# A change to a kernel

A Trainium2 kernel in raw Bass. Each change is traced through the code before it is run; then its result is given, and at the end why.

## The inputs

From the reference program:

~~~python
kernel_name = 'mk_dlrm_tower_d1_rec_r8_059f27'
~~~

The reference program's inputs, by name, type and shape:

~~~text
dense_ctx: float32 [2048, 16]
ids: int32 [2048, 26]
tbl_0: float32 [12500, 32]
tbl_1: float32 [1000, 32]
tbl_2: float32 [1250, 32]
tbl_3: float32 [1250, 32]
tbl_4: float32 [1250, 32]
tbl_5: float32 [1000, 32]
tbl_6: float32 [12500, 32]
tbl_7: float32 [1250, 32]
tbl_8: float32 [12500, 32]
tbl_9: float32 [1250, 32]
tbl_10: float32 [12500, 32]
tbl_11: float32 [12500, 32]
tbl_12: float32 [12500, 32]
tbl_13: float32 [125000, 32]
tbl_14: float32 [12500, 32]
tbl_15: float32 [125000, 32]
tbl_16: float32 [1000, 32]
tbl_17: float32 [12500, 32]
tbl_18: float32 [125000, 32]
tbl_19: float32 [12500, 32]
tbl_20: float32 [125000, 32]
tbl_21: float32 [1250, 32]
tbl_22: float32 [1250, 32]
tbl_23: float32 [125000, 32]
tbl_24: float32 [1250, 32]
tbl_25: float32 [1250, 32]
W_top1: float32 [272, 512]
b_top1: float32 [512]
W_top2: float32 [512, 256]
b_top2: float32 [256]
W_top3: float32 [256, 1]
L0_rec_W1: float32 [128, 26, 26]
L0_rec_b1: float32 [128]
L0_rec_W2: float32 [128, 128, 26]
L0_rec_b2: float32 [128]
~~~

## The kernel

This version passes the check below.

~~~python
from contextlib import ExitStack
import concourse.bass as bass
from concourse import mybir
F32 = mybir.dt.float32
I32 = mybir.dt.int32
U32 = mybir.dt.uint32
ALU = mybir.AluOpType
ACT = mybir.ActivationFunctionType
P = 128
F = 26
K = 32
Q4 = P // K
NB = 2048
BLK = 2 * P
BLOCKS = NB // BLK
OCT = 4
H = 128
D1, D2, DC = 512, 256, 16
NA, NX = 13, 5
NY = NA - 2
J0 = NY
def triangle(lo, hi):
    return [(l, l + 1, l, hi) for l in range(lo, hi)]
SEG_A = [(0, NX, NX, NY), (NY, NA, 0, NY), (NY, NY + 1, NY, NA), (NY + 1, NA, NY + 1, NA)]
SEG_XY = triangle(0, NX) + triangle(NX, NY)
SEG_B = triangle(NA, F)
def place(segs, c):
    out = []
    for s in segs:
        out.append((c,) + s)
        c += (s[1] - s[0]) * (s[3] - s[2])
    return out, c
PA, C_XY = place(SEG_A, F)
PXY, C_B = place(SEG_XY, C_XY)
PB, NQ = place(SEG_B, C_B)
R0 = C_B
R1 = NQ - C_XY
N0 = F - J0 + 1
N1 = F + 1
GJ = 9
S_J0, S_U, S_G0, S_J1 = 0, F - J0, F - J0 + 1, F - J0 + 2
S_G1, S_AB = S_J1 + F, S_J1 + F + 1
NS = S_AB + 2
V1W = F * F + 2
def weight_scale(np):
    pair = {}
    for c, l0, l1, m0, m1 in PA + PXY + PB:
        for l in range(l0, l1):
            for m in range(m0, m1):
                pair[c + (l - l0) * (m1 - m0) + m - m0] = (min(l, m), max(l, m))
    w = np.zeros((P, NS), np.float32)
    times = {1: 6, 2: 2, 3: 1}
    for r in range(F, R0):
        l, m = pair[r]
        w[r, S_G0] = 0.5 if l == m else 1.0
        for j in range(max(J0, m), F):
            w[r, S_J0 + j - J0] = 1.0 / times[len({l, m, j})]
    w[:F, S_U] = 1.0
    for r in range(R1):
        l, m = pair[C_XY + r]
        if l >= NA:
            w[r, S_G1] = 0.5 if l == m else 1.0
        for j in range(F):
            own = (j < NA or j >= m) if l >= NA else (j < NY and (j >= m or j < NX <= l))
            if own:
                w[r, S_J1 + j] = 1.0 / times[len({l, m, j})]
    w[:GJ * NA, S_AB] = 1.0
    w[:(F - NA - GJ) * NA, S_AB + 1] = 1.0
    return w
def dlrm_program(nc, ids, tables, dense_t, w1, w2t, b1, b2, wt1, bt1, wt2, bt2, wt3, scale, ident, out):
    with ExitStack() as ctx:
        def sb(name, shape, dt=F32):
            return ctx.enter_context(nc.sbuf_tensor(name + "_sb", shape, dt))
        def sem(name):
            return ctx.enter_context(nc.semaphore(name))
        bank = ctx.enter_context(nc.psum_tensor("bank", [P, 8, 512], F32))
        shared = sb("shared", [P, max(F * V1W, (N0 + N1) * BLK + NS * H)])
        V1 = shared[:, 0:F * V1W].rearrange("p (j x) -> p j x", x=V1W)
        V1p = V1[:, :, 0:F * F].rearrange("p j (l m) -> p j l m", m=F)
        T0 = shared[:, 0:N0 * BLK].rearrange("p (j b) -> p j b", b=BLK)
        T1 = shared[:, N0 * BLK:(N0 + N1) * BLK].rearrange("p (j b) -> p j b", b=BLK)
        V = shared[:, (N0 + N1) * BLK:(N0 + N1) * BLK + NS * H].rearrange("p (s h) -> p s h", h=H)
        Qb = [sb(f"products{u}", [P, max(NQ * K, NS * P)]) for u in range(2)]
        Q = [q[:, 0:NQ * K].rearrange("p (c b) -> p c b", b=K) for q in Qb]
        SP = Qb[1][:, 0:NS * P].rearrange("p (s r) -> p s r", r=P)
        BD = [sb(f"blockdiag{u}", [P, K, Q4, N1]) for u in range(2)]
        E = [sb(f"embedding{u}", [P, F * K]) for u in range(2)]
        idx_all = sb("idx_all", [P, NB // P, F], I32)
        idx = [sb(f"idx{u}", [P, F], I32) for u in range(2)]
        GA = sb("gram_ab", [P, 2, BLK])
        w1_sb = sb("w1", [P, F, F])
        w1s = sb("w1_sym", [P, V1W])
        w2_sb = sb("w2", [P, F, H])
        scale_sb = sb("scale", [P, NS])
        ident_sb = sb("ident", [P, P])
        b_sb = sb("cin_bias", [P, 2])
        bk_sb = sb("cin_bias_k", [P, 2])
        dense_sb = sb("dense", [DC, NB])
        wt1_sb = sb("w_top1", [P, 2, D1])
        wt1d_sb = sb("w_top1_dense", [DC, D1])
        bt1_sb = sb("b_top1", [P, D1 // P])
        wt2_sb = sb("w_top2", [P, D1 // P, D2])
        bt2_sb = sb("b_top2", [P, D2 // P])
        wt3_sb = sb("w_top3", [P, D2 // P])
        z_sb = sb("z", [P, 2, BLK])
        h1_sb = sb("h1", [P, D1 // P, BLK])
        h2_sb = sb("h2", [P, D2 // P, BLK])
        y_sb = sb("y", [1, BLK])
        s_ids = sem("ids_loaded")
        s_wload = sem("cin_weights_loaded")
        s_tload = sem("top_weights_loaded")
        s_zero = sem("zeroed")
        s_w1s = sem("w1_sym_ready")
        s_v1 = sem("v1_products_ready")
        s_v1a = sem("v1_copied_by_act")
        s_v1d = sem("v1_copied_by_dve")
        s_add = sem("weight_sums_step")
        s_vt = sem("weights_transposed")
        s_v = sem("weights_scaled")
        s_bk = sem("cin_bias_ready")
        s_idx = [sem(f"tile_indices_copied{u}") for u in range(2)]
        s_emb = [sem(f"embeddings_gathered{u}") for u in range(2)]
        s_et = [sem(f"embeddings_transposed{u}") for u in range(2)]
        s_q = [sem(f"products_ready{u}") for u in range(2)]
        s_bd = [sem(f"blockdiag_ready{u}") for u in range(2)]
        s_p0 = sem("octet_rows0_ready")
        s_p1 = [sem(f"octet_rows1_ready{u}") for u in range(2)]
        s_e0 = [sem(f"rows0_copied{r}") for r in range(2)]
        s_e1 = [sem(f"rows1_copied{r}") for r in range(2)]
        s_gab = sem("gram_ab_moved")
        s_z = sem("z_ready")
        s_za = sem("z1_copied_by_act")
        s_zd = sem("z2_copied_by_dve")
        s_h1 = sem("h1_ready")
        s_h1a = sem("h1_copied_by_act")
        s_h1d = sem("h1_copied_by_dve")
        s_h2 = sem("h2_ready")
        s_h2a = sem("h2_copied_by_act")
        s_h2d = sem("h2_copied_by_dve")
        s_y = sem("y_ready")
        s_yd = sem("y_copied_by_dve")
        s_out = sem("y_stored")
        GATHERED = 16 * F
        W_LOADS = 16 * 7
        T_LOADS = 16 * 7
        QUADS = -(-NS // 4)
        block = ctx.enter_context(nc.Block())
        @block.sync
        def _(sp):
            sp.dma_start(idx_all[:], ids.rearrange("(t p) f -> p t f", p=P)).then_inc(s_ids, 16)
            for dst, src in ((w1_sb[:], w1), (w2_sb[:], w2t), (scale_sb[:], scale), (ident_sb[:], ident),
                             (w1s[:, F * F:F * F + 1], b1), (b_sb[:, 0:1], b1), (b_sb[:, 1:2], b2)):
                sp.dma_start(dst, src).then_inc(s_wload, 16)
            for dst, src in ((dense_sb[:], dense_t),
                             (wt1_sb[:], wt1[0:2 * H].rearrange("(c p) n -> p c n", p=P)),
                             (wt1d_sb[:], wt1[2 * H:2 * H + DC]),
                             (wt2_sb[:], wt2.rearrange("(c p) n -> p c n", p=P)),
                             (bt1_sb[:], bt1), (bt2_sb[:], bt2), (wt3_sb[:], wt3)):
                sp.dma_start(dst, src).then_inc(s_tload, 16)
            with sp.Fori(0, BLOCKS) as g:
                for r in range(2):
                    sp.wait_ge(s_e0[r], OCT * (g + 1))
                sp.wait_ge(s_z, g)
                for n in range(F - NA):
                    r = n % GJ * NA
                    sp.dma_start(GA[r:r + NA, n // GJ, :], T0[0:NA, NA - J0 + n, :]).then_inc(s_gab, 16)
                sp.wait_ge(s_yd, g + 1)
                sp.dma_start(out.rearrange("(g b) o -> g o b", b=BLK)[g], y_sb[:]).then_inc(s_out, 16)
            sp.wait_ge(s_out, 16 * BLOCKS)
        @block.gpsimd
        def _(pool):
            pool.wait_ge(s_ids, 16)
            with pool.Fori(0, BLOCKS) as g:
                for u in range(2):
                    pool.wait_ge(s_emb[u], GATHERED * g)
                    pool.tensor_copy(idx[u][:], idx_all[:, 2 * g + u, :]).then_inc(s_idx[u], 1)
                    pool.wait_ge(s_idx[u], g + 1)
                    pool.wait_ge(s_et[u], g)
                    pool.nop(nofuse=True)
                    for f in range(F):
                        pool.indirect_dma_start(
                            out=E[u][:, f * K:(f + 1) * K], out_offset=None, in_=tables[f],
                            in_offset=bass.IndirectOffsetOnAxis(ap=idx[u][:, f:f + 1].bitcast(U32), axis=0),
                        ).then_inc(s_emb[u], 16)
        @block.tensor
        def _(pe):
            pe.wait_ge(s_wload, W_LOADS)
            pe.wait_ge(s_w1s, 1)
            half = V1W // 2
            for j in range(F):
                if j >= 4:
                    pe.wait_ge((s_v1a, s_v1d)[j % 2], (j - 4) // 2 + 1)
                b = j % 4 * 2
                for n in range(2):
                    mm = pe.matmul(bank[:, b + n, 0:half], w2_sb[:, j, :], w1s[:, n * half:(n + 1) * half],
                                   start=True, stop=True)
                mm.then_inc(s_v1, 1)
            pe.wait_ge(s_v1a, F // 2)
            pe.wait_ge(s_v1d, F // 2)
            pe.wait_ge(s_add, 4)
            for i in range(QUADS):
                if i >= 8:
                    pe.wait_ge(s_v, i - 7)
                for s in range(4 * i, min(4 * i + 4, NS)):
                    mm = pe.transpose(bank[:, i % 8, s % 4 * H:(s % 4 + 1) * H], SP[:, s, :], ident_sb[:])
                mm.then_inc(s_vt, 1)
            pe.wait_ge(s_v, QUADS)
            pe.wait_ge(s_tload, T_LOADS)
            with pe.Fori(0, BLOCKS) as g:
                for u in range(2):
                    pe.wait_ge(s_q[u], g + 1)
                    pe.wait_ge(s_bd[u], g + 1)
                    for o in range(OCT):
                        r = o % 2
                        pe.wait_ge(s_e0[r], OCT * g + 2 * u + o // 2)
                        for b in range(8):
                            mm = pe.matmul(bank[0:R0, r, b * Q4 * N0:(b + 1) * Q4 * N0],
                                           Q[u][:, 0:R0, 8 * o + b], BD[u][:, 8 * o + b, :, J0:N1],
                                           start=True, stop=True)
                        mm.then_inc(s_p0, 1)
                        pe.wait_ge(s_e1[r], OCT * g + 2 * u + o // 2)
                        for b in range(8):
                            mm = pe.matmul(bank[0:R1, 2 + 2 * r + b // 4, b % 4 * Q4 * N1:(b % 4 + 1) * Q4 * N1],
                                           Q[u][:, C_XY:NQ, 8 * o + b], BD[u][:, 8 * o + b, :, :],
                                           start=True, stop=True)
                        mm.then_inc(s_p1[u], 1)
                for r in range(2):
                    pe.wait_ge(s_e0[r], OCT * (g + 1))
                    pe.wait_ge(s_e1[r], OCT * (g + 1))
                for s in range(N0):
                    pe.matmul(bank[:, 6, 0:BLK], V[0:R0, S_J0 + s, :], T0[0:R0, s, :], start=(s == 0), stop=False)
                for s in range(F):
                    pe.matmul(bank[:, 6, 0:BLK], V[0:R1, S_J1 + s, :], T1[0:R1, s, :], start=False, stop=(s == F - 1))
                pe.matmul(bank[:, 7, 0:BLK], V[0:R0, S_G0, :], T0[0:R0, N0 - 1, :], start=True, stop=False)
                pe.matmul(bank[:, 7, 0:BLK], V[0:R1, S_G1, :], T1[0:R1, N1 - 1, :], start=False, stop=False)
                pe.wait_ge(s_gab, 16 * (F - NA) * (g + 1))
                for c, rows in enumerate((GJ * NA, (F - NA - GJ) * NA)):
                    mm = pe.matmul(bank[:, 7, 0:BLK], V[0:rows, S_AB + c, :], GA[0:rows, c, :],
                                   start=False, stop=(c == 1))
                mm.then_inc(s_z, 1)
                pe.wait_ge(s_za, g + 1)
                pe.wait_ge(s_zd, g + 1)
                for c in range(D1 // P):
                    n = slice(c * P, (c + 1) * P)
                    pe.matmul(bank[:, 2 + c, 0:BLK], wt1d_sb[:, n], dense_sb[:, bass.ds(g * BLK, BLK)],
                              start=True, stop=False)
                    pe.matmul(bank[:, 2 + c, 0:BLK], wt1_sb[:, 0, n], z_sb[:, 0, :], start=False, stop=False)
                    pe.matmul(bank[:, 2 + c, 0:BLK], wt1_sb[:, 1, n], z_sb[:, 1, :],
                              start=False, stop=True).then_inc(s_h1, 1)
                pe.wait_ge(s_h1a, 2 * (g + 1))
                pe.wait_ge(s_h1d, 2 * (g + 1))
                for c in range(D2 // P):
                    for k in range(D1 // P):
                        mm = pe.matmul(bank[:, c, 0:BLK], wt2_sb[:, k, c * P:(c + 1) * P], h1_sb[:, k, :],
                                       start=(k == 0), stop=(k == D1 // P - 1))
                    mm.then_inc(s_h2, 1)
                pe.wait_ge(s_h2a, g + 1)
                pe.wait_ge(s_h2d, g + 1)
                for k in range(D2 // P):
                    mm = pe.matmul(bank[0:1, 6, 0:BLK], wt3_sb[:, k:k + 1], h2_sb[:, k, :],
                                   start=(k == 0), stop=(k == D2 // P - 1))
                mm.then_inc(s_y, 1)
        @block.scalar
        def _(act):
            for j in range(0, F, 2):
                act.wait_ge(s_v1, j + 1)
                b = j % 4 * 2
                act.activation(V1[:, j, :].rearrange("p (n x) -> p n x", n=2), bank[:, b:b + 2, 0:V1W // 2],
                               ACT.Copy).then_inc(s_v1a, 1)
            act.wait_ge(s_zero, 1)
            act.wait_ge(s_add, 4)
            T0o = T0.rearrange("p j (u q o b) -> p u o j q b", u=2, q=Q4, o=OCT)
            T1o = T1.rearrange("p j (u q o k b) -> p u o k j q b", u=2, q=Q4, o=OCT, k=2)
            with act.Fori(0, BLOCKS) as g:
                act.wait_ge(s_z, g)
                for u in range(2):
                    act.wait_ge(s_et[u], g + 1)
                    act.wait_ge(s_p1[u], OCT * g)
                    for q in range(Q4):
                        rows = slice(q * K, (q + 1) * K)
                        ins = act.activation(BD[u][rows, :, q, 0:F],
                                             Q[u][rows, 0:F, :].rearrange("p i b -> p b i"), ACT.Copy)
                    ins.then_inc(s_bd[u], 1)
                    for o in range(OCT):
                        r = o % 2
                        n = 2 * OCT * g + OCT * u + o
                        act.wait_ge(s_p0, n + 1)
                        act.activation(T0o[0:R0, u, o],
                                       bank[0:R0, r, :].rearrange("p (b q j) -> p j q b", b=8, q=Q4),
                                       ACT.Copy).then_inc(s_e0[r], 1)
                        act.wait_ge(s_p1[u], OCT * g + o + 1)
                        for k in range(2):
                            ins = act.activation(
                                T1o[0:R1, u, o, k],
                                bank[0:R1, 2 + 2 * r + k, 0:4 * Q4 * N1].rearrange("p (b q j) -> p j q b", b=4, q=Q4),
                                ACT.Copy)
                        ins.then_inc(s_e1[r], 1)
                act.wait_ge(s_bk, 1)
                act.wait_ge(s_z, g + 1)
                act.activation(z_sb[:, 0, :], bank[:, 7, 0:BLK], ACT.Identity, bias=bk_sb[:, 0:1]).then_inc(s_za, 1)
                for c in (0, 2):
                    act.wait_ge(s_h1, 4 * g + c + 1)
                    act.activation(h1_sb[:, c, :], bank[:, 2 + c, 0:BLK], ACT.Relu,
                                   bias=bt1_sb[:, c:c + 1]).then_inc(s_h1a, 1)
                act.wait_ge(s_h2, 2 * g + 1)
                act.activation(h2_sb[:, 0, :], bank[:, 0, 0:BLK], ACT.Relu,
                               bias=bt2_sb[:, 0:1]).then_inc(s_h2a, 1)
        @block.vector
        def _(dve):
            dve.memset(w1s[:, F * F + 1:V1W], 0.0)
            dve.wait_ge(s_wload, W_LOADS)
            dve.tensor_tensor(w1s[:, 0:F * F].rearrange("p (l m) -> p l m", m=F), w1_sb[:],
                              w1_sb[:].rearrange("p l m -> p m l"), ALU.add).then_inc(s_w1s, 1)
            dve.tensor_scalar(bk_sb[:], b_sb[:], float(K), None, ALU.mult).then_inc(s_bk, 1)
            for u in range(2):
                dve.memset(BD[u][:], 0.0)
            dve.memset(SP, 0.0).then_inc(s_add, 1)
            dve.wait_ge(s_add, 1)
            for u in range(2):
                for q in range(Q4):
                    ins = dve.memset(BD[u][q * K:(q + 1) * K, :, q, F:N1], 1.0)
            ins.then_inc(s_zero, 1)
            for j in range(1, F, 2):
                dve.wait_ge(s_v1, j + 1)
                b = j % 4 * 2
                dve.tensor_copy(V1[:, j, :].rearrange("p (n x) -> p n x", n=2),
                                bank[:, b:b + 2, 0:V1W // 2]).then_inc(s_v1d, 1)
            dve.wait_ge(s_v1a, F // 2)
            dve.wait_ge(s_v1d, F // 2)
            sums = [(S_J0, J0, F, 0, PA + PXY), (S_J1, 0, NY, C_XY, PXY), (S_J1, 0, F, C_XY, PB)]
            def target(s0, j0, j1, c0, seg):
                c, l0, l1, m0, m1 = seg
                n = (l1 - l0) * (m1 - m0)
                return SP[:, s0:s0 + j1 - j0, c - c0:c - c0 + n].rearrange("p j (l m) -> p j l m", l=l1 - l0)
            for s0, j0, j1, c0, segs in sums:
                for seg in segs:
                    c, l0, l1, m0, m1 = seg
                    ins = dve.tensor_tensor(target(s0, j0, j1, c0, seg), V1p[:, j0:j1, l0:l1, m0:m1],
                                            V1p[:, m0:m1, l0:l1, j0:j1].rearrange("p m l j -> p j l m"), ALU.add)
            ins.then_inc(s_add, 1)
            dve.wait_ge(s_add, 2)
            for s0, j0, j1, c0, segs in sums:
                for seg in segs:
                    c, l0, l1, m0, m1 = seg
                    ins = dve.tensor_tensor(target(s0, j0, j1, c0, seg), target(s0, j0, j1, c0, seg),
                                            V1p[:, l0:l1, m0:m1, j0:j1].rearrange("p l m j -> p j l m"), ALU.add)
            ins.then_inc(s_add, 1)
            w1p = w1s[:, 0:F * F].rearrange("p (l m) -> p l m", m=F)
            dve.tensor_copy(SP[:, S_U, 0:F], V1[:, :, F * F])
            for s, c0, segs in ((S_G0, 0, PA + PXY), (S_G1, C_XY, PB)):
                for c, l0, l1, m0, m1 in segs:
                    n = (l1 - l0) * (m1 - m0)
                    dve.tensor_copy(SP[:, s, c - c0:c - c0 + n].rearrange("p (l m) -> p l m", l=l1 - l0),
                                    w1p[:, l0:l1, m0:m1])
            for c, (ja, jb) in enumerate(((NA, NA + GJ), (NA + GJ, F))):
                ins = dve.tensor_copy(SP[:, S_AB + c, 0:(jb - ja) * NA].rearrange("p (j i) -> p j i", i=NA),
                                      w1p[:, ja:jb, 0:NA])
            ins.then_inc(s_add, 1)
            for i in range(QUADS):
                n = min(4, NS - 4 * i)
                dve.wait_ge(s_vt, i + 1)
                dve.tensor_tensor(V[:, 4 * i:4 * i + n, :],
                                  bank[:, i % 8, 0:n * H].rearrange("p (s h) -> p s h", h=H),
                                  scale_sb[:, 4 * i:4 * i + n].unsqueeze(2).broadcast_to([P, n, H]),
                                  ALU.mult).then_inc(s_v, 1)
            with dve.Fori(0, BLOCKS) as g:
                for u in range(2):
                    dve.wait_ge(s_emb[u], GATHERED * (g + 1))
                    dve.wait_ge(s_p1[u], OCT * g)
                    dve.transpose(Q[u][:, 0:F, :].rearrange("p i b -> p (i b)"), E[u][:]).then_inc(s_et[u], 1)
                    dve.wait_ge(s_et[u], g + 1)
                    for c, l0, l1, m0, m1 in PA + PXY + PB:
                        L, M = l1 - l0, m1 - m0
                        ins = dve.tensor_tensor(
                            Q[u][:, c:c + L * M, :].rearrange("p (l m) b -> p l m b", l=L),
                            Q[u][:, l0:l1, :].unsqueeze(2).broadcast_to([P, L, M, K]),
                            Q[u][:, m0:m1, :].unsqueeze(1).broadcast_to([P, L, M, K]), ALU.mult)
                    ins.then_inc(s_q[u], 1)
                dve.wait_ge(s_z, g + 1)
                dve.tensor_scalar(z_sb[:, 1, :], bank[:, 6, 0:BLK], bk_sb[:, 1:2], None, ALU.add).then_inc(s_zd, 1)
                for c in (1, 3):
                    dve.wait_ge(s_h1, 4 * g + c + 1)
                    dve.tensor_scalar(h1_sb[:, c, :], bank[:, 2 + c, 0:BLK], bt1_sb[:, c:c + 1], 0.0,
                                      ALU.add, ALU.max).then_inc(s_h1d, 1)
                dve.wait_ge(s_h2, 2 * g + 2)
                dve.tensor_scalar(h2_sb[:, 1, :], bank[:, 1, 0:BLK], bt2_sb[:, 1:2], 0.0,
                                  ALU.add, ALU.max).then_inc(s_h2d, 1)
                dve.wait_ge(s_y, g + 1)
                dve.wait_ge(s_out, 16 * g)
                dve.tensor_copy(y_sb[:], bank[0:1, 6, 0:BLK]).then_inc(s_yd, 1)
def kernel(**inputs):
    import numpy as np
    import concourse.bacc as bacc
    from concourse import mybir
    from concourse.bass_utils import run_bass_kernel_spmd as run
    nc = bacc.Bacc("TRN2", target_bir_lowering=False, num_devices=1)
    arrays = {}
    def given(name, a):
        arrays[name] = np.ascontiguousarray(a)
        return nc.dram_tensor(name, arrays[name].shape, mybir.dt.from_np(arrays[name].dtype),
                              kind="ExternalInput").ap()
    args = [
        given("ids", inputs["ids"]),
        [given(f"tbl_{f}", inputs[f"tbl_{f}"]) for f in range(F)],
        given("dense_t", np.asarray(inputs["dense_ctx"]).T),
        given("w1", inputs["L0_rec_W1"]),
        given("w2t", np.asarray(inputs["L0_rec_W2"]).transpose(1, 2, 0)),
        given("b1", np.asarray(inputs["L0_rec_b1"]).reshape(H, 1)),
        given("b2", np.asarray(inputs["L0_rec_b2"]).reshape(H, 1)),
        given("w_top1_in", inputs["W_top1"]),
        given("b_top1_in", np.asarray(inputs["b_top1"]).reshape(D1 // P, P).T),
        given("w_top2_in", inputs["W_top2"]),
        given("b_top2_in", np.asarray(inputs["b_top2"]).reshape(D2 // P, P).T),
        given("w_top3_in", np.asarray(inputs["W_top3"]).reshape(D2 // P, P).T),
        given("weight_scale", weight_scale(np)),
        given("identity", np.eye(P, dtype=np.float32)),
    ]
    out = nc.dram_tensor("y_out", (NB, 1), F32, kind="ExternalOutput").ap()
    dlrm_program(nc, *args, out)
    return run(nc, [arrays], core_ids=[0]).results[0]["y_out"]
~~~

## The check

Each version is built for the chip and then run in the instruction-level simulator with its race detector on. The run must end, and the outputs must be finite and agree with the reference within bounds. A version can fail by a data race, a semaphore race, a deadlock, NaN or inf, wrong values, a read of memory that it has not written, or a refusal by the build. The simulator fills memory that was never written with NaN and refuses most reads of bytes that still belong to an earlier tile.

## Change 1, to the kernel above

~~~diff
--- before.py
+++ after.py
@@ -95,7 +95,9 @@
         ident_sb = sb("ident", [P, P])
         b_sb = sb("cin_bias", [P, 2])
         bk_sb = sb("cin_bias_k", [P, 2])
-        dense_sb = sb("dense", [DC, NB])
+        dense_y = sb("dense_and_y", [K + 1, NB])
+        dense_sb = dense_y[0:DC, :]
+        y_sb = dense_y[K:K + 1, :]
         wt1_sb = sb("w_top1", [P, 2, D1])
         wt1d_sb = sb("w_top1_dense", [DC, D1])
         bt1_sb = sb("b_top1", [P, D1 // P])
@@ -105,7 +107,6 @@
         z_sb = sb("z", [P, 2, BLK])
         h1_sb = sb("h1", [P, D1 // P, BLK])
         h2_sb = sb("h2", [P, D2 // P, BLK])
-        y_sb = sb("y", [1, BLK])
         s_ids = sem("ids_loaded")
         s_wload = sem("cin_weights_loaded")
         s_tload = sem("top_weights_loaded")
@@ -140,6 +141,7 @@
         s_y = sem("y_ready")
         s_yd = sem("y_copied_by_dve")
         s_out = sem("y_stored")
+        FREE = 1
         GATHERED = 16 * F
         W_LOADS = 16 * 7
         T_LOADS = 16 * 7
@@ -151,7 +153,7 @@
             for dst, src in ((w1_sb[:], w1), (w2_sb[:], w2t), (scale_sb[:], scale), (ident_sb[:], ident),
                              (w1s[:, F * F:F * F + 1], b1), (b_sb[:, 0:1], b1), (b_sb[:, 1:2], b2)):
                 sp.dma_start(dst, src).then_inc(s_wload, 16)
-            for dst, src in ((dense_sb[:], dense_t),
+            for dst, src in ((dense_sb, dense_t),
                              (wt1_sb[:], wt1[0:2 * H].rearrange("(c p) n -> p c n", p=P)),
                              (wt1d_sb[:], wt1[2 * H:2 * H + DC]),
                              (wt2_sb[:], wt2.rearrange("(c p) n -> p c n", p=P)),
@@ -159,23 +161,22 @@
                 sp.dma_start(dst, src).then_inc(s_tload, 16)
             with sp.Fori(0, BLOCKS) as g:
                 for r in range(2):
-                    sp.wait_ge(s_e0[r], OCT * (g + 1))
-                sp.wait_ge(s_z, g)
+                    sp.wait_ge(s_e0[r], OCT * (g + 1) + FREE)
+                sp.wait_ge(s_z, g + FREE)
                 for n in range(F - NA):
                     r = n % GJ * NA
                     sp.dma_start(GA[r:r + NA, n // GJ, :], T0[0:NA, NA - J0 + n, :]).then_inc(s_gab, 16)
-                sp.wait_ge(s_yd, g + 1)
-                sp.dma_start(out.rearrange("(g b) o -> g o b", b=BLK)[g], y_sb[:]).then_inc(s_out, 16)
-            sp.wait_ge(s_out, 16 * BLOCKS)
+            sp.wait_ge(s_yd, BLOCKS)
+            sp.dma_start(out.rearrange("b o -> o b"), y_sb).then_inc(s_out, 16)
+            sp.wait_ge(s_out, 16)
         @block.gpsimd
         def _(pool):
             pool.wait_ge(s_ids, 16)
             with pool.Fori(0, BLOCKS) as g:
                 for u in range(2):
-                    pool.wait_ge(s_emb[u], GATHERED * g)
+                    pool.wait_ge(s_et[u], g + FREE)
                     pool.tensor_copy(idx[u][:], idx_all[:, 2 * g + u, :]).then_inc(s_idx[u], 1)
                     pool.wait_ge(s_idx[u], g + 1)
-                    pool.wait_ge(s_et[u], g)
                     pool.nop(nofuse=True)
                     for f in range(F):
                         pool.indirect_dma_start(
@@ -206,27 +207,30 @@
                 mm.then_inc(s_vt, 1)
             pe.wait_ge(s_v, QUADS)
             pe.wait_ge(s_tload, T_LOADS)
+            pe.sem_inc(s_z, FREE)
+            for u in range(2):
+                pe.sem_inc(s_p1[u], FREE)
             with pe.Fori(0, BLOCKS) as g:
                 for u in range(2):
                     pe.wait_ge(s_q[u], g + 1)
                     pe.wait_ge(s_bd[u], g + 1)
                     for o in range(OCT):
                         r = o % 2
-                        pe.wait_ge(s_e0[r], OCT * g + 2 * u + o // 2)
+                        pe.wait_ge(s_e0[r], OCT * g + 2 * u + o // 2 + FREE)
                         for b in range(8):
                             mm = pe.matmul(bank[0:R0, r, b * Q4 * N0:(b + 1) * Q4 * N0],
                                            Q[u][:, 0:R0, 8 * o + b], BD[u][:, 8 * o + b, :, J0:N1],
                                            start=True, stop=True)
                         mm.then_inc(s_p0, 1)
-                        pe.wait_ge(s_e1[r], OCT * g + 2 * u + o // 2)
+                        pe.wait_ge(s_e1[r], OCT * g + 2 * u + o // 2 + FREE)
                         for b in range(8):
                             mm = pe.matmul(bank[0:R1, 2 + 2 * r + b // 4, b % 4 * Q4 * N1:(b % 4 + 1) * Q4 * N1],
                                            Q[u][:, C_XY:NQ, 8 * o + b], BD[u][:, 8 * o + b, :, :],
                                            start=True, stop=True)
                         mm.then_inc(s_p1[u], 1)
                 for r in range(2):
-                    pe.wait_ge(s_e0[r], OCT * (g + 1))
-                    pe.wait_ge(s_e1[r], OCT * (g + 1))
+                    pe.wait_ge(s_e0[r], OCT * (g + 1) + FREE)
+                    pe.wait_ge(s_e1[r], OCT * (g + 1) + FREE)
                 for s in range(N0):
                     pe.matmul(bank[:, 6, 0:BLK], V[0:R0, S_J0 + s, :], T0[0:R0, s, :], start=(s == 0), stop=False)
                 for s in range(F):
@@ -271,11 +275,14 @@
             act.wait_ge(s_add, 4)
             T0o = T0.rearrange("p j (u q o b) -> p u o j q b", u=2, q=Q4, o=OCT)
             T1o = T1.rearrange("p j (u q o k b) -> p u o k j q b", u=2, q=Q4, o=OCT, k=2)
+            for r in range(2):
+                act.sem_inc(s_e0[r], FREE)
+                act.sem_inc(s_e1[r], FREE)
             with act.Fori(0, BLOCKS) as g:
-                act.wait_ge(s_z, g)
+                act.wait_ge(s_z, g + FREE)
                 for u in range(2):
-                    act.wait_ge(s_et[u], g + 1)
-                    act.wait_ge(s_p1[u], OCT * g)
+                    act.wait_ge(s_et[u], g + 1 + FREE)
+                    act.wait_ge(s_p1[u], OCT * g + FREE)
                     for q in range(Q4):
                         rows = slice(q * K, (q + 1) * K)
                         ins = act.activation(BD[u][rows, :, q, 0:F],
@@ -288,7 +295,7 @@
                         act.activation(T0o[0:R0, u, o],
                                        bank[0:R0, r, :].rearrange("p (b q j) -> p j q b", b=8, q=Q4),
                                        ACT.Copy).then_inc(s_e0[r], 1)
-                        act.wait_ge(s_p1[u], OCT * g + o + 1)
+                        act.wait_ge(s_p1[u], OCT * g + o + 1 + FREE)
                         for k in range(2):
                             ins = act.activation(
                                 T1o[0:R1, u, o, k],
@@ -296,7 +303,7 @@
                                 ACT.Copy)
                         ins.then_inc(s_e1[r], 1)
                 act.wait_ge(s_bk, 1)
-                act.wait_ge(s_z, g + 1)
+                act.wait_ge(s_z, g + 1 + FREE)
                 act.activation(z_sb[:, 0, :], bank[:, 7, 0:BLK], ACT.Identity, bias=bk_sb[:, 0:1]).then_inc(s_za, 1)
                 for c in (0, 2):
                     act.wait_ge(s_h1, 4 * g + c + 1)
@@ -307,6 +314,8 @@
                                bias=bt2_sb[:, 0:1]).then_inc(s_h2a, 1)
         @block.vector
         def _(dve):
+            for u in range(2):
+                dve.sem_inc(s_et[u], FREE)
             dve.memset(w1s[:, F * F + 1:V1W], 0.0)
             dve.wait_ge(s_wload, W_LOADS)
             dve.tensor_tensor(w1s[:, 0:F * F].rearrange("p (l m) -> p l m", m=F), w1_sb[:],
@@ -366,9 +375,9 @@
             with dve.Fori(0, BLOCKS) as g:
                 for u in range(2):
                     dve.wait_ge(s_emb[u], GATHERED * (g + 1))
-                    dve.wait_ge(s_p1[u], OCT * g)
+                    dve.wait_ge(s_p1[u], OCT * g + FREE)
                     dve.transpose(Q[u][:, 0:F, :].rearrange("p i b -> p (i b)"), E[u][:]).then_inc(s_et[u], 1)
-                    dve.wait_ge(s_et[u], g + 1)
+                    dve.wait_ge(s_et[u], g + 1 + FREE)
                     for c, l0, l1, m0, m1 in PA + PXY + PB:
                         L, M = l1 - l0, m1 - m0
                         ins = dve.tensor_tensor(
@@ -376,7 +385,7 @@
                             Q[u][:, l0:l1, :].unsqueeze(2).broadcast_to([P, L, M, K]),
                             Q[u][:, m0:m1, :].unsqueeze(1).broadcast_to([P, L, M, K]), ALU.mult)
                     ins.then_inc(s_q[u], 1)
-                dve.wait_ge(s_z, g + 1)
+                dve.wait_ge(s_z, g + 1 + FREE)
                 dve.tensor_scalar(z_sb[:, 1, :], bank[:, 6, 0:BLK], bk_sb[:, 1:2], None, ALU.add).then_inc(s_zd, 1)
                 for c in (1, 3):
                     dve.wait_ge(s_h1, 4 * g + c + 1)
@@ -386,8 +395,7 @@
                 dve.tensor_scalar(h2_sb[:, 1, :], bank[:, 1, 0:BLK], bt2_sb[:, 1:2], 0.0,
                                   ALU.add, ALU.max).then_inc(s_h2d, 1)
                 dve.wait_ge(s_y, g + 1)
-                dve.wait_ge(s_out, 16 * g)
-                dve.tensor_copy(y_sb[:], bank[0:1, 6, 0:BLK]).then_inc(s_yd, 1)
+                dve.tensor_copy(y_sb[:, bass.ds(g * BLK, BLK)], bank[0:1, 6, 0:BLK]).then_inc(s_yd, 1)
 def kernel(**inputs):
     import numpy as np
     import concourse.bacc as bacc
~~~

### Trace

**Step 1. The hunks in order.**
- `dense_sb` and `y_sb` become views of one tensor `dense_y [33, 2048]`: partitions 0..15 and partition 32. The old `y_sb [1, BLK]` goes.
- `FREE = 1` is added.
- The dense load takes `dense_sb` without `[:]`.
- SP: `s_e0` and `s_z` waits gain FREE; the per-block store becomes one store after the loop.
- Pool: `wait_ge(s_emb[u], GATHERED * g)` is removed, and the `s_et[u]` wait moves ahead of the index copy with FREE.
- PE: `sem_inc` on `s_z` and `s_p1[0..1]`; `s_e0`/`s_e1` waits gain FREE.
- ACT: `sem_inc` on `s_e0[0..1]` and `s_e1[0..1]`; `s_z`, `s_et`, `s_p1` waits gain FREE.
- DVE: `sem_inc` on `s_et[0..1]`; `s_p1`, `s_et`, `s_z` waits gain FREE; the `s_out` wait goes; the y copy writes column slice g.

**Step 2. Is every wait on a shifted semaphore shifted?** The five families are:
- `s_z`: SP `g + FREE`, ACT `g + FREE` and `g + 1 + FREE`, DVE `g + 1 + FREE`.
- `s_p1`: ACT `OCT * g + FREE` and `OCT * g + o + 1 + FREE`, DVE `OCT * g + FREE`.
- `s_et`: Pool `g + FREE`, ACT and DVE `g + 1 + FREE`.
- `s_e0`: SP once, PE twice.
- `s_e1`: PE twice.

That is all the uses in the listing. `s_p0`, `s_q`, `s_bd`, `s_gab` and `s_yd` receive no additional increment; the first four keep their thresholds, and `s_yd` is now waited for once, at `BLOCKS`. No wait is left one too low.

**Step 3. Values by hand.** `s_e0[r]` gets two increments per u, thus 4 per block.
- At g=0, u=0, o=0 PE wants 0+0+0+1 = 1, met by ACT's `sem_inc`. At o=2 it wants 2, hence the first copy from that bank.
- At g=3, u=1, o=3, r=1 it wants 12+2+1+1 = 16; earlier copies number 12+2+1 = 15, plus FREE is 16.
- At g=7, the end wait is 32+1 = 33, and 32 copies plus FREE give it.
- `s_p1[u]` gets 4 per block: ACT at g=7, o=3 wants 28+3+1+1 = 33, again the right matmul.
- `s_et[u]` at g=7: DVE wants 9, from eight transposes plus FREE.

The arithmetic matches the old gating exactly.

**Step 4. Can the opening increments deadlock?** DVE increments `s_et` first of all, so Pool starts at g=0 after the ids load. ACT increments `s_e0`/`s_e1` after its V1 copies and `s_add` 4; `s_add` 4 comes from DVE after `s_v1a`, already past, and `s_v1d`. PE increments `s_z` and `s_p1` after `s_v` QUADS and `s_tload`. DVE issues all of the `s_v` work before its loop, where the first `s_p1 >= 1` wait stands. ACT's first `s_z >= 1` wait follows its own `sem_inc` lines, so PE finds `s_e0` at 1. SP issued every load before its loop. There is no cycle.

**Step 5. Could a later increment meet a threshold meant for the opening one?** If a `sem_inc` and a completion increment were unordered, a wait at 1 could be ambiguous.
- The first `s_p1` matmul increment needs `s_q >= 1`, which DVE raises only after its `s_p1 >= 1` wait, met by the `sem_inc` alone.
- The first transpose on `s_et` needs `s_emb`, from Pool after `s_et >= 1`.
- The first `s_e0`/`s_e1` copy needs a PE matmul that follows PE's wait at 1 on that semaphore.
- The first `s_z` matmul needs `s_bd` from ACT, behind ACT's wait at 1, and `s_gab` from SP, behind SP's.

Each family is causally ordered. The Trainium skill's PSUM page warns that an increment on a sequencer instruction is no completion signal. Does any consumer use these as one? DVE overwriting SP (Q[1]) is covered by its `s_vt` waits; T0 over V1 by ACT's `s_add` 4, whose DVE readers have finished; the V1 banks by `s_v1a`, `s_v1d` and `s_v`; BD by `s_zero`. None relies on the opening increment for finished work.

**Step 6. The removed Pool wait on `s_emb`.** At g=1 Pool overwrites `idx[u]`, which 26 gathers of g=0 read. Pool now waits `s_et[u] >= 2`. The second increment is transpose 0's, issued after `dve.wait_ge(s_emb[u], GATHERED * (g + 1))` = 416 = 26·16, the full sum. So all gathers have landed, and E[u] has been read too. Gathers of g=1 cannot add to `s_emb` before DVE's wait at 416 has passed. At g=7 the wait is 8, transpose 6. Covered.

**Step 7. Removed SP waits inside the loop.** SP no longer stops on `s_yd`. At g=1 it needs `s_e0[r] >= 9` and `s_z >= 2`. The latter is block 0's last GA matmul, so GA is free, and PE has passed its `s_gab >= 208` wait. T0 rows 0..12 are read after both residues' copies, which is all of T0. ACT rewrites T0 only after `s_z`, which follows `s_gab`. These waits carry the protection without `s_yd`.

**Step 8. The y path.** DVE copies `bank[0:1, 6, 0:256]` to partition 32, columns 256g..256g+255. Columns 0..2047 are covered over g=0..7 with no repeat, so `s_out` is not required for reuse. Is the partition change legal? The start is at a quadrant; the skill's VectorE rule judges input and output quadrants separately and merely holds the instruction. One PSUM fp32 input and an fp32 SBUF output are allowed. The slice is of an AP with `bass.ds`, as `dense_sb` is now too. PE reads only partitions 0..15 of `dense_y`, DVE writes only 32: no shared bytes. Partitions 16..31 stay unread.

The final store waits `s_yd >= 8`, all eight copies, then sends `[1, 2048]` to `out` viewed `"b o -> o b"`, also `[1, 2048]` in row order. `s_out >= 16` is the full count.

**Step 9. Bank 6 after losing the `s_out` wait.** PE's next z group overwrites bank 6 behind `s_q` of block g+1, raised by DVE products issued after the y copy on DVE's strict FIFO queue. Removing `s_out` moves neither instruction, and DVE's intermediate wait on its transpose stands between them. `y_ready` still gates the read. Space falls: `dense_y` takes 8192 bytes per partition where the old pair took 9216.

**Step 10. Weighing.** No fault is found. The riskiest new access is the Pool overwrite of `idx[u]`, closed by `pool.wait_ge(s_et[u], g + FREE)` through DVE's full `s_emb` wait. What remains is whether the builder accepts `sem_inc` and the sliced views, where no printed rule objects. The forecast is a pass.

Verdict before the run: it passes the check (chance of passing: 85 in 100).

### Result

The version passed the check.

## Why change 1 passed

A near version was refused by the build:

~~~text
AssertionError: ran out of SBUF while allocating tensor y_sb (dt.float32[1, 2048]); need 8192B, have 4544B (base=224800, top=229344)
  line 426, in kernel: dlrm_program(nc, *args, out)
  line 108, in dlrm_program: y_sb = sb("y", [1, NB])
  line 73, in sb: return ctx.enter_context(nc.sbuf_tensor(name + "_sb", shape, dt))
~~~

From that version to this one:

~~~diff
--- before.py
+++ after.py
@@ -96,5 +96,7 @@
         b_sb = sb("cin_bias", [P, 2])
         bk_sb = sb("cin_bias_k", [P, 2])
-        dense_sb = sb("dense", [DC, NB])
+        dense_y = sb("dense_and_y", [K + 1, NB])
+        dense_sb = dense_y[0:DC, :]
+        y_sb = dense_y[K:K + 1, :]
         wt1_sb = sb("w_top1", [P, 2, D1])
         wt1d_sb = sb("w_top1_dense", [DC, D1])
@@ -106,5 +108,4 @@
         h1_sb = sb("h1", [P, D1 // P, BLK])
         h2_sb = sb("h2", [P, D2 // P, BLK])
-        y_sb = sb("y", [1, NB])
         s_ids = sem("ids_loaded")
         s_wload = sem("cin_weights_loaded")
@@ -153,5 +154,5 @@
                              (w1s[:, F * F:F * F + 1], b1), (b_sb[:, 0:1], b1), (b_sb[:, 1:2], b2)):
                 sp.dma_start(dst, src).then_inc(s_wload, 16)
-            for dst, src in ((dense_sb[:], dense_t),
+            for dst, src in ((dense_sb, dense_t),
                              (wt1_sb[:], wt1[0:2 * H].rearrange("(c p) n -> p c n", p=P)),
                              (wt1d_sb[:], wt1[2 * H:2 * H + DC]),
@@ -167,5 +168,5 @@
                     sp.dma_start(GA[r:r + NA, n // GJ, :], T0[0:NA, NA - J0 + n, :]).then_inc(s_gab, 16)
             sp.wait_ge(s_yd, BLOCKS)
-            sp.dma_start(out.rearrange("b o -> o b"), y_sb[:]).then_inc(s_out, 16)
+            sp.dma_start(out.rearrange("b o -> o b"), y_sb).then_inc(s_out, 16)
             sp.wait_ge(s_out, 16)
         @block.gpsimd
@@ -395,5 +396,5 @@
                                   ALU.add, ALU.max).then_inc(s_h2d, 1)
                 dve.wait_ge(s_y, g + 1)
-                dve.tensor_copy(y_sb[:, bass.ds(g * BLK, BLK)],bank[0:1, 6, 0:BLK]).then_inc(s_yd, 1)
+                dve.tensor_copy(y_sb[:, bass.ds(g * BLK, BLK)], bank[0:1, 6, 0:BLK]).then_inc(s_yd, 1)
 def kernel(**inputs):
     import numpy as np
~~~

The change keeps every block's `y` on chip, so `y_sb` grows from `[1, BLK]` to 2048 columns. Space is where it could most easily have broken.

The near version declared `sb("y", [1, NB])` as a tensor of its own. The build refused it: `need 8192B, have 4544B (base=224800, top=229344)`. One row costs its full 2048 × 4 = 8192 bytes per partition, though it uses only one partition; it was 3648 bytes short.

`dense_y = sb("dense_and_y", [K + 1, NB])` pays those 8192 bytes once. `dense_sb` takes partitions 0 to 15, and `y_sb = dense_y[K:K + 1, :]` takes partition 32, so no bytes are shared. The earlier passing kernel needed 8192 + 1024 = 9216 for the pair. By these sizes the new version should end near 224800.

The deciding rule, that partition count saves no space, comes from the message. The Trainium skill's SBUF page gives about 208 KiB (212992 bytes) usable. The message's top of 229344 is an address 32 bytes under that page's 224 KiB active, so it does not contradict the page. The printed tensors up to `h2` sum to 208080 bytes, and the base of 224800 lies 16720 bytes above that sum, about the 16 KiB that the page sets aside for descriptor scratch.

Dropping the `s_out` wait is safe because each block writes its own 256 columns and the store waits on `s_yd` for `BLOCKS`. The dropped `s_emb` wait is replaced by `s_et`, which rises past its opening FREE only after all 416 counts of a block. A chip run was not made.

The trace in hindsight. Step 9 decided the case on space: 8192 bytes against 8192 + 1024 = 9216, so the change shrinks what already fitted. Step 8 closed the sharing of the tensor, with rows 0 to 15 apart from row 32, and step 6 closed the removed Pool wait.

The recounts hold: thresholds 16, 33 and 9 in step 3, 416 in step 6, 9 and 208 in step 7. Step 10 left open whether the builder accepts `sem_inc` and the sliced views; the pass settles that for this build and simulator. No step rested on left-out lines.

To carry over. When a change enlarges a buffer that uses few partitions, count its free-dimension bytes against the space left. If it is packed into another tensor's idle partitions, check that the two views share no partition and that each keeps its own waits.
